# A change to a kernel

A Trainium2 kernel in Tile. Each change is traced through the code before it is run; then its result is given, and at the end why.

## The inputs

From the reference program:

~~~python
kernel_name = 'mk_cond_resid_d2_seqx_r2_c85c95'
~~~

The reference program's inputs, by name, type and shape:

~~~text
x: float32 [8, 512, 512]
cond_1024: float32 [8, 512]
L0_cond_base_layer: float32 [512, 512]
L0_cond_w1: float32 [512, 512]
L0_cond_b1: float32 [512]
L0_cond_w2: float32 [512, 8192]
L0_cond_b2: float32 [8192]
L0_cond_ln_g: float32 [512]
L0_cond_ln_b: float32 [512]
L1_cond_router_W: float32 [1024, 8]
L1_cond_router_bias: float32 [8]
L1_cond_w1: float32 [512, 1024]
L1_cond_w3: float32 [512, 1024]
L1_cond_w2: float32 [1024, 512]
L1_cond_W1e: float32 [8, 512, 512]
L1_cond_W2e: float32 [8, 512, 512]
~~~

## The kernel

This version passes the check below.

~~~python
from contextlib import ExitStack
import concourse.bass as bass
import concourse.tile as tile
from concourse import mybir
from concourse.masks import make_identity
from concourse._compat import with_exitstack
F32 = mybir.dt.float32
F16 = mybir.dt.float16
I32 = mybir.dt.int32
U32 = mybir.dt.uint32
AF = mybir.ActivationFunctionType
ALU = mybir.AluOpType
AX = mybir.AxisListType
P = 128
D = 512
NB = 8
NT = 32
NE = 8
HS = 1024
RANK = 8
NSLOT = 71
NFULL = 64
WHERE = 8
AHEAD = 1
PIECES = (1, 3, 4)
LATE = (2, 10)
ASIDE0 = (1, 3)
NST = 5
PRE = (0, 5, 3, 4, 1)
POST = (2, 6, 7)
LN_EPS = 1e-5
SX = 16.0
SBASE = 16.0
SXA = 64.0
SH = 64.0
SW = 1024.0
SZ = 4.0
SG = 0.25
PASSES = ((0, 0), (0, 1), (1, 0))
@with_exitstack
def cond_resid_kernel(
    ctx: ExitStack,
    tc: tile.TileContext,
    x: bass.AP,
    cond: bass.AP,
    base_layer: bass.AP,
    c_w1: bass.AP,
    c_b1: bass.AP,
    c_w2: bass.AP,
    c_b2: bass.AP,
    ln_g: bass.AP,
    ln_b: bass.AP,
    router_W: bass.AP,
    router_bias: bass.AP,
    s_w1: bass.AP,
    s_w3: bass.AP,
    s_w2: bass.AP,
    W1e: bass.AP,
    W2e: bass.AP,
    out: bass.AP,
):
    nc = tc.nc
    PSUM = bass.MemoryType.PSUM
    xf = x.flatten_outer_dims()
    cst = ctx.enter_context(tc.tile_pool(name="cst", bufs=1, side="left"))
    big = ctx.enter_context(tc.tile_pool(name="big", bufs=1, side="left"))
    dram = ctx.enter_context(tc.tile_pool(name="dram", bufs=1, space=bass.MemoryType.DRAM))
    ps = ctx.enter_context(tc.tile_pool(name="ps", bufs=1, space=PSUM))
    x2d = dram.tile([NT * P, 2 * D], F16, name="x2d")
    bd = dram.tile([NB * 4 * P, D], F32, name="bd")
    yd = dram.tile([NSLOT * P, D], F32, name="yd")
    def bank(tag, bufs, name, shape=(P, 512), dtype=F32):
        return ps.tile(list(shape), dtype, tag=tag, bufs=bufs, name=name)
    def split(hi, lo, src, scale):
        last = split_hi(hi, src, scale)
        split_lo(hi, lo, src, scale)
        return last
    def split_hi(hi, src, scale):
        return nc.scalar.activation(hi, src, AF.Copy, scale=scale)
    def split_lo(hi, lo, src, scale):
        nc.vector.scalar_tensor_tensor(lo, src, scale, hi, op0=ALU.mult, op1=ALU.subtract)
    def split_aside(hi, lo, src, scale):
        nc.scalar.activation(src, src, AF.Copy, scale=scale)
        nc.scalar.activation(hi, src, AF.Copy)
        nc.gpsimd.tensor_tensor(lo, src, hi, op=ALU.subtract)
    identF = cst.tile([P, P], F32, name="identF")
    make_identity(nc, identF)
    bias8 = cst.tile([P, NE], F32, name="bias8")
    s_all = cst.tile([P, NT, NE], F32, name="s_all")
    r16 = cst.tile([P, 4, 16], F16, name="r16")
    tb = cst.tile([P, NB, NE], F32, name="tb")
    sl = cst.tile([P, 2, NT], U32, name="sl")
    gate = cst.tile([P, 2, NT], F32, name="gate")
    ids = cst.tile([P, NSLOT], U32, name="ids")
    eidx = cst.tile([1, NSLOT + 1], I32, name="eidx")
    xt = big.tile([P, NB, 4, 2, 4, P], F16, name="xt")
    ws1 = big.tile([P, 2, 4, HS], F16, name="ws1")
    ws3 = big.tile([P, 2, 4, HS], F16, name="ws3")
    ws2 = big.tile([P, 2, 8, D], F16, name="ws2")
    wk = ctx.enter_context(tc.tile_pool(name="wk", bufs=1, side="left", reuse_waits="tile"))
    w2e = xt.rearrange("p e t h c m -> p e (t h c m)").rearrange("p e (h c o) -> p e h c o", h=2, c=4)
    room = [w[:, h].rearrange("p c n -> p (c n)")[:, k * 2048 : (k + 1) * 2048] for w in (ws1, ws3) for h in range(2) for k in range(2)]
    w2st, w2hl = room[:NST], [v.rearrange("p (h w) -> p h w", h=2) for v in room[NST:]]
    w2st = [v.bitcast(F32) for v in w2st]
    ws2v = ws2.rearrange("p a f o -> p (a f o)")
    y0a = ws2v[:, 4096:8192].bitcast(F32).rearrange("p (t o) -> p t o", t=4)
    def transposed(dst, src):
        return nc.sync.dma_start_transpose(dst, src)
    def stile(tag, bufs, name, shape=(P, D), dtype=F32):
        return wk.tile(list(shape), dtype, tag=tag, bufs=bufs, name=name)
    def shared_blocks(blocks):
        prev = None
        def second(lo, hi):
            b, f, a, py, _ = prev
            for t in range(lo, hi):
                for i, (ha, hw) in enumerate(PASSES):
                    nc.tensor.matmul(
                        py[t],
                        a[:, ha, t * P : (t + 1) * P],
                        ws2[:, hw, f, :],
                        start=(f == 0 and i == 0),
                        stop=(f == 7 and i == 2),
                    )
        def finished():
            b, f, _, py, finish = prev
            if f == 7:
                for t in range(4):
                    finish(b, t, py[t])
        py = None
        for b, xsrc, finish in blocks:
            for f in range(8):
                pp = []
                for i, w in enumerate((ws1, ws3)):
                    pp.append(bank(("p1", "p3")[i], 1, f"pp{b}_{f}_{i}"))
                    n = 0
                    for c in range(4):
                        for hw, hx in PASSES:
                            nc.tensor.matmul(
                                pp[i],
                                w[:, hw, c, f * P : (f + 1) * P],
                                xsrc[:, :, hx, c, :],
                                start=(n == 0),
                                stop=(n == 11),
                            )
                            n += 1
                    if i == 0:
                        s = stile("s", 2, f"s{b}_{f}")
                        mark["act"] = nc.scalar.activation(s, pp[0], AF.Silu, scale=1.0 / SW)
                    yield b, f, i
                mark["dve"] = nc.vector.tensor_tensor(s, pp[1], s, op=ALU.mult)
                a = stile("aT", 2, f"a{b}_{f}", (P, 2, D), F16)
                split(a[:, 0, :], a[:, 1, :], s, SG / SW)
                if prev is not None:
                    second(0, 2)
                    yield b, f, 2
                    second(2, 4)
                    finished()
                    yield b, f, 3
                if f == 0:
                    py = [bank("py", 4, f"py{b}_{t}") for t in range(4)]
                prev = (b, f, a, py, finish)
        yield None
        second(0, 4)
        finished()
    mark = {}
    KS = 1.0 / (SG * SW * 3.0)
    spot = cst.tile([P, 1], F32, name="spot")
    def warm_table(func, after=None):
        with tc.issue_after(after.ins) if after is not None else ExitStack():
            nc.scalar.activation(spot, identF[:, 0:1], func)
    rest = {}
    def preload(b, t):
        if t < 4 and b != PRE[-1]:
            rest[b, t] = wtile("xg", 3, f"rest{b}_{t}", (P, 2 * D), F16)
            r0 = b * 512 + t * P
            nc.sync.dma_start(rest[b, t], x2d[r0 : r0 + P, :])
    def finish_pre(b, t, py):
        r0 = b * 512 + t * P
        acc = stile("fx", 3, f"facc{b}_{t}")
        if b == PRE[-1]:
            if t % 2:
                nc.scalar.activation(acc, py, AF.Copy, scale=KS)
            else:
                nc.vector.tensor_scalar_mul(acc, py, KS)
        else:
            xh = rest.pop((b, t))
            nc.vector.scalar_tensor_tensor(acc, py, KS, xh[:, 0:D], op0=ALU.mult, op1=ALU.add)
            nc.vector.tensor_tensor(acc, acc, xh[:, D : 2 * D], op=ALU.add)
            preload(b, t + 3)
        nc.sync.dma_start(bd[r0 : r0 + P, :], acc)
    with ExitStack() as c12:
        p12 = c12.enter_context(tc.tile_pool(name="p12", bufs=1, side="right", reuse_waits="tile"))
        identH = p12.tile([P, P], F16, name="identH")
        nc.vector.tensor_copy(identH, identF)
        y0r = p12.tile([P, 2, 4, D], F32, name="y0r")
        def y0_of(b, t):
            if b == 0:
                return y0a[:, t, :]
            if b < 3:
                return y0r[:, b - 1, t, :]
            return early(b + 3)[:, t, :]
        b1sb = p12.tile([P, 4], F32, name="b1sb")
        rwsb = p12.tile([P, 8, NE], F32, name="rwsb")
        b2sb = p12.tile([P, 2, 4, RANK], F32, name="b2sb")
        bw = p12.tile([P, 2, 4, D], F16, name="bw")
        def early(b):
            v = xt[:, b].rearrange("p t h c m -> p (t h c m)").bitcast(F32)
            return v.rearrange("p (c o) -> p c o", c=4)
        def base_weights(c):
            st = early(5)[:, c, :]
            nc.sync.dma_start(st, base_layer[c * P : (c + 1) * P, :])
            d = st[:, c * P : (c + 1) * P]
            nc.vector.scalar_tensor_tensor(d, identF, 2.0, d, op0=ALU.mult, op1=ALU.add)
            split(bw[:, 0, c, :], bw[:, 1, c, :], st, SBASE)
        def x_load(b, h):
            xs = p12.tile([P, 2, D], F32, tag="stg", bufs=4, name=f"xs{b}_{h}")
            r0 = b * 512 + h * 256
            nc.sync.dma_start(xs, xf[r0 : r0 + 256, :].rearrange("(t p) c -> p t c", p=P))
            return xs
        def x_turn(b, t, xs):
            pt = bank("tr", 2, f"xp{b}_{t}", (P, 4, P))
            for c in range(4):
                nc.tensor.transpose(pt[:, c, :], xs[:, c * P : (c + 1) * P], identF)
            split(xt[:, b, t, 0], xt[:, b, t, 1], pt, SX)
        def x_block(b):
            for h in range(2):
                xs = x_load(b, h)
                for i in range(2):
                    x_turn(b, 2 * h + i, xs[:, i, :])
        def base_mm(po, b, t, stop, part=(0, 12)):
            for n in range(*part):
                hx, hb = PASSES[n % 3]
                nc.tensor.matmul(
                    po,
                    xt[:, b, t, hx, n // 3, :],
                    bw[:, hb, n // 3, :],
                    start=(n == 0),
                    stop=(stop and n == 11),
                )
        def base_block(b):
            for t in range(4):
                po = bank(("p1", "p3")[t % 2], 1, f"pb{b}_{t}")
                base_mm(po, b, t, True)
                nc.scalar.activation(y0_of(b, t), po, AF.Copy, scale=1.0 / (SX * SBASE))
        ones8 = p12.tile([NB, P], F32, name="ones8")
        nc.vector.memset(ones8, 1.0)
        four = early(6)[:, 0, 256 : 256 + NB]
        nc.vector.tensor_reduce(
            four, identF.rearrange("p (c m) -> p m c", c=4)[:, 0:NB, :], AX.X, ALU.add
        )
        opening = c12.enter_context(ExitStack())
        opening.enter_context(
            tc.manual_schedule(engines={mybir.EngineType.DVE, mybir.EngineType.Activation})
        )
        cond_sb = p12.tile([NB, D], F32, tag="x2", bufs=2, name="cond_sb")
        gb = w2hl[-1][:NB].rearrange("p h w -> p (h w)").bitcast(F32).rearrange("p (a d) -> p a d", a=2)
        warm_table(AF.Sqrt)
        for t in range(4):
            xs = p12.tile([P, D], F32, tag="stg", bufs=4, name=f"xs0_{t}")
            nc.sync.dma_start(xs, xf[t * P : (t + 1) * P, :])
            base_weights(t)
            if t == 0:
                nc.sync.dma_start(cond_sb, cond)
                nc.sync.dma_start(gb[:, 0, :], ln_g[None, :].to_broadcast([NB, D]))
                nc.sync.dma_start(gb[:, 1, :], ln_b[None, :].to_broadcast([NB, D]))
            x_turn(0, t, xs)
            if t == 2:
                cT = early(6)[:, 0, 0:256].rearrange("p (i c m) -> p i c m", i=2, c=4)
                nc.gpsimd.memset(cT, 0.0)
                pct = bank("py", 4, "pct", (P, 2, 4, NB))
                for i, src in enumerate((ae, cond_sb)):
                    for c in range(4):
                        nc.tensor.transpose(pct[:, i, c, :], src[:, c * P : (c + 1) * P], identF[:NB, :NB])
                nc.vector.tensor_copy(cT[:, :, :, 0:NB], pct)
            if t == 1:
                stats = p12.tile([NB, 6], F32, name="stats")
                nc.vector.bn_stats(stats, cond_sb)
                mv = p12.tile([NB, 2], F32, name="mv")
                nc.vector.bn_aggr(mv, stats)
                ve = p12.tile([NB, 1], F32, name="ve")
                nc.vector.tensor_scalar_add(ve, mv[:, 1:2], LN_EPS)
                rec = p12.tile([NB, 1], F32, name="rec")
                nc.vector.reciprocal(rec, ve)
                rs0 = p12.tile([NB, 1], F32, name="rs0")
                nc.scalar.activation(rs0, rec, AF.Sqrt)
                warm_table(AF.Gelu)
                tn = p12.tile([NB, 1], F32, name="tn")
                nc.vector.tensor_mul(tn, rs0, rs0)
                nc.vector.tensor_mul(tn, tn, ve)
                nc.vector.tensor_scalar(tn, tn, -0.5, 1.5, op0=ALU.mult, op1=ALU.add)
                rs = p12.tile([NB, 1], F32, name="rs")
                nc.vector.tensor_mul(rs, rs0, tn)
                ae = p12.tile([NB, D], F32, tag="x2", bufs=2, name="ae")
                nc.vector.tensor_scalar(ae, cond_sb, mv[:, 0:1], rs, op0=ALU.subtract, op1=ALU.mult)
                nc.vector.tensor_mul(ae, ae, gb[:, 0, :])
                nc.vector.tensor_add(ae, ae, gb[:, 1, :])
        w1st = early(7)
        for h in range(2):
            nc.sync.dma_start(
                w1st[:, 2 * h : 2 * h + 2, :],
                c_w1[h * 256 : (h + 1) * 256, :].rearrange("(c p) j -> p c j", p=P),
            )
        with nc.allow_non_contiguous_dma(reason="small vectors"):
            nc.sync.dma_start(b1sb, c_b1.rearrange("(c p) -> p c", p=P))
        phc = bank("py", 4, "phc")
        for c in range(4):
            nc.tensor.matmul(
                phc[32 * c : 32 * c + 32, :], cT[:, 0, c, :], w1st[:, c, :], start=True, stop=True
            )
        hc = p12.tile([P, D], F32, tag="x2", bufs=2, name="hc")
        nc.scalar.activation(hc, phc, AF.Copy)
        pht = bank("py", 4, "pht", (P, 4, NB))
        for j in range(4):
            nc.tensor.matmul(pht[:, j, :], hc[:, j * P : (j + 1) * P], four, start=True, stop=True)
        hF = p12.tile([P, 4, NB], F32, name="hF")
        opening.close()
        for j in range(4):
            nc.scalar.activation(hF[:, j, :], pht[:, j, :], AF.Gelu, bias=b1sb[:, j : j + 1])
        h16 = p12.tile([P, 4, 16], F16, name="h16")
        split(h16[:, :, 0:8], h16[:, :, 8:16], hF, SH)
        x_block(1)
        with nc.allow_non_contiguous_dma(reason="small vectors"):
            nc.sync.dma_start(rwsb, router_W.rearrange("(c p) e -> p c e", p=P))
            nc.sync.dma_start(b2sb, c_b2.rearrange("(a c p r) -> p a c r", a=2, p=P, r=RANK))
        nc.sync.dma_start(bias8, router_bias[None, :].to_broadcast([P, NE]))
        split(r16[:, :, 0:8], r16[:, :, 8:16], rwsb[:, 0:4, :], SW)
        ptl = bank("py", 4, "ptl", (NB, NE))
        for c in range(4):
            nc.tensor.matmul(
                ptl, cT[:, 1, c, 0:NB], rwsb[:, 4 + c, :], start=(c == 0), stop=(c == 3)
            )
        tl = p12.tile([NB, NE], F32, name="tl")
        nc.vector.tensor_copy(tl, ptl)
        tld = p12.tile([NB, NB, NE], F32, name="tld")
        nc.vector.tensor_tensor(
            tld,
            tl[:, None, :].to_broadcast([NB, NB, NE]),
            identF[:NB, :NB, None].to_broadcast([NB, NB, NE]),
            op=ALU.mult,
        )
        ptb = bank("py", 4, "ptb", (P, NB, NE))
        nc.tensor.matmul(ptb, ones8, tld, start=True, stop=True)
        nc.vector.tensor_copy(tb, ptb)
        pxw = [bank("py", 4, f"pxw{a}", (P, 4, RANK, 16)) for a in range(2)]
        xab = [p12.tile([P, NB, 4 * RANK], F32, tag="sz", bufs=6, name=f"xab{a}") for a in range(2)]
        xbp = p12.tile([P, NB, 4, P], F16, name="xbp")
        xap = p12.tile([P, NB, 4, 32], F16, name="xap")
        nc.gpsimd.memset(xap.rearrange("p b c m -> p (b c m)").bitcast(F32), 0.0)
        nc.gpsimd.memset(xbp.rearrange("p b c m -> p (b c m)").bitcast(F32), 0.0)
        xbt = p12.tile([P, NB, D], F16, name="xbt")
        def w2_piece(n):
            a, ch, kc = n // 16, (n // 4) % 4, n % 4
            st, wh = w2st[n % NST], w2hl[n % (8 - NST)]
            c0 = a * 4096 + ch * 1024
            nc.sync.dma_start(st, c_w2[kc * P : (kc + 1) * P, c0 : c0 + 1024])
            split(wh[:, 0, :], wh[:, 1, :], st, SW)
            for r in range(RANK):
                for hw in range(2):
                    nc.tensor.matmul(
                        pxw[a][:, ch, r, :],
                        wh[:, hw, :].rearrange("p (d r) -> p r d", r=RANK)[:, r, :],
                        h16[:, kc, :],
                        start=(ch == 0 and kc == 0 and r == 0 and hw == 0),
                        stop=(ch == 3 and kc == 3 and r == RANK - 1 and hw == 1),
                        skip_group_check=True,
                    )
        def w2_end(a):
            xr = p12.tile([P, 4 * RANK, NB], F32, tag="x2", bufs=2, name=f"xr{a}")
            nc.vector.tensor_reduce(
                xr, pxw[a].rearrange("p c r (h b) -> p (c r) b h", h=2), AX.X, ALU.add
            )
            nc.vector.scalar_tensor_tensor(
                xab[a].rearrange("p b m -> p m b"),
                xr,
                1.0 / (SH * SW),
                b2sb[:, a].rearrange("p c r -> p (c r)")[:, :, None].to_broadcast([P, 4 * RANK, NB]),
                op0=ALU.mult,
                op1=ALU.add,
            )
        def parts(a, dst, bs, lo):
            v = xab[a][:, bs].rearrange("p b (c r) -> p (b c) r", c=4)
            d = dst[:, bs].rearrange("p b c m -> p (b c) m")
            nc.scalar.activation(d[:, :, 0:8], v, AF.Copy, scale=SXA)
            nc.vector.scalar_tensor_tensor(
                d[:, :, lo : lo + 8], v, SXA, d[:, :, 0:8], op0=ALU.mult, op1=ALU.subtract
            )
            return d
        def xa_parts():
            d = parts(0, xap, slice(0, NB), 8)
            nc.vector.tensor_copy(d[:, :, 16:32], d[:, :, 0:16])
        def xb_parts(bs):
            d = parts(1, xbp, bs, 16)
            nc.vector.tensor_copy(d[:, :, 8:16], d[:, :, 0:8])
            nc.vector.tensor_copy(d[:, :, 24:32], d[:, :, 16:24])
            nc.vector.tensor_copy(d[:, :, 32:64], d[:, :, 0:32])
            nc.vector.tensor_copy(d[:, :, 64:128], d[:, :, 0:64])
        def xb_turn(b):
            pt = bank("tr", 2, f"xbtp{b}", (P, 4, P), F16)
            for c in range(4):
                nc.tensor.transpose(pt[:, c, :], xbp[:, b, c, :], identH)
            nc.vector.tensor_copy(xbt[:, b, :], pt.rearrange("p c o -> p (c o)"))
        szs = {}
        def lowrank_z(b, tag="tr", bufs=2):
            pz = bank(tag, bufs, f"pz{b}")
            for c in range(4):
                for q in range(4):
                    nc.tensor.matmul(
                        pz[32 * q : 32 * q + 32, :],
                        xap[:, b, c, :],
                        xt[:, b, :, q % 2, c, :],
                        start=(c == 0),
                        stop=(c == 3),
                    )
            szs[b] = sz = p12.tile([P, 512], F16, tag="sz", bufs=6, name=f"sz{b}")
            k = SZ / (SX * SXA)
            nc.scalar.activation(sz, pz, AF.Copy, scale=k)
            nc.vector.scalar_tensor_tensor(
                sz[64:, :], pz[64:, :], k, sz[64:, :], op0=ALU.mult, op1=ALU.subtract
            )
        for b in range(5):
            if b:
                x_block(b + 1)
            for n in range(8 * b - 1 if b else 0, 8 * b + 7):
                if n < 32:
                    w2_piece(n)
                    if n == 15:
                        w2_end(0)
                        xa_parts()
            base_block(b)
        def x2_begin(b, t, fused, po):
            nc.tensor.matmul(po, szs[b][:, t * P : (t + 1) * P], xbt[:, b, :], start=not fused, stop=True)
            if fused:
                return po, 1.0 / (SX * SBASE)
            x2 = p12.tile([P, D], F32, tag="x2", bufs=2, name=f"x2_{b}_{t}")
            nc.vector.scalar_tensor_tensor(
                x2, po, 1.0 / (SZ * SXA), y0_of(b, t), op0=ALU.mult, op1=ALU.add
            )
            return x2, 1.0
        def x2_end(b, t, x2, scale):
            xh = p12.tile([P, 2, D], F16, tag="x2h", bufs=4, name=f"x2h{b}_{t}")
            split_hi(xh[:, 0, :], x2, scale)
            if b == 0 and t in ASIDE0:
                nc.gpsimd.tensor_tensor(xh[:, 1, :], x2, xh[:, 0, :], op=ALU.subtract)
            else:
                split_lo(xh[:, 0, :], xh[:, 1, :], x2, scale)
            r0 = b * 512 + t * P
            xh = xh.rearrange("p h c -> p (h c)")
            mark["turn"] = transposed(xt[:, b, t].rearrange("p h c m -> p (h c) m"), xh)
            if b:
                nc.sync.dma_start(x2d[r0 : r0 + P, :], xh)
            else:
                stores.append((x2d[r0 : r0 + P, :], xh))
        stores = []
        def x2_tile(b, t, fused):
            po = bank("tr", 2, f"pl{b}_{t}")
            if fused:
                base_mm(po, b, t, False)
            x2_end(b, t, *x2_begin(b, t, fused, po))
        def scores(b):
            prt = bank("tr", 2, f"prt{b}", (P, 4, 16))
            for t in range(4):
                for c in range(4):
                    for hx in range(2):
                        nc.tensor.matmul(
                            prt[:, t, :],
                            xt[:, b, t, hx, c, :],
                            r16[:, c, :],
                            start=(c == 0 and hx == 0),
                            stop=(c == 3 and hx == 1),
                        )
            lg = s_all[:, 4 * b : 4 * b + 4, :]
            nc.vector.tensor_reduce(lg, prt.rearrange("p t (h e) -> p t e h", h=2), AX.X, ALU.add)
            nc.vector.scalar_tensor_tensor(
                lg,
                lg,
                1.0 / SW,
                tb[:, b : b + 1, :].to_broadcast([P, 4, NE]),
                op0=ALU.mult,
                op1=ALU.add,
            )
        def x_late(b, t):
            room = p12.tile([P, 2, D], F32, tag="stg", bufs=4, name=f"xs{b}_{t}")
            xs, xh = room[:, 0, :], room[:, 1, :].bitcast(F16).rearrange("p (h c) -> p h c", h=2)
            r0 = b * 512 + t * P
            nc.sync.dma_start(xs, xf[r0 : r0 + P, :])
            xlate[b, t] = xs, xh
        xlate = {}
        def x_late_split(b, t):
            xs, xh = xlate[b, t]
            split_aside(xh[:, 0, :], xh[:, 1, :], xs, SX)
        def x_late_turn(b, t):
            _, xh = xlate.pop((b, t))
            transposed(
                xt[:, b, t].rearrange("p h c m -> p (h c) m"), xh.rearrange("p h c -> p (h c)")
            )
        def load_shared(n):
            if n < 8:
                w, dst, c = (s_w1, ws1, n) if n < 4 else (s_w3, ws3, n - 4)
                src = w[c * P : (c + 1) * P, :]
                hi, lo = dst[:, 0, c, :], dst[:, 1, c, :]
                if n in (6, 7):
                    pieces = []
                    for i in range(2):
                        cols = slice(i * D, (i + 1) * D)
                        tag, bufs = ("fx", 3) if n == 6 or i == 0 else ("aT", 2)
                        st = stile(tag, bufs, f"wst{n}_{i}")
                        nc.sync.dma_start(st, src[:, cols])
                        pieces.append((hi[:, cols], lo[:, cols], st))
                    return pieces
                if n in (4, 5):
                    st = ws2v[:, (n - 4) * 2048 : (n - 3) * 2048].bitcast(F32)
                else:
                    st = p12.tile([P, 1024], F32, tag="stg", bufs=4, name=f"wst{n}")
                nc.sync.dma_start(st, src)
                return [(hi, lo, st)]
            st = p12.tile([P, 1024], F32, tag="stg", bufs=4, name=f"wst{n}")
            f = 2 * (n - 8)
            sv = st.rearrange("p (f o) -> p f o", f=2)
            nc.sync.dma_start(
                sv, s_w2[f * P : (f + 2) * P, :].rearrange("(f p) o -> p f o", p=P)
            )
            return [(ws2[:, 0, f : f + 2, :], ws2[:, 1, f : f + 2, :], sv)]
        def each(how, pieces):
            for hi, lo, st in pieces:
                how(*((hi,) if how is split_hi else (hi, lo)), st, SW)
        def base5(t, part=(0, 12)):
            if t == len(pls):
                pls.append(bank("py", 4, f"pl5_{t}"))
            base_mm(pls[t], 5, t, False, part)
        pls = []
        ctx.enter_context(tc.manual_schedule(engines={mybir.EngineType.PE}))
        with tc.manual_schedule(
            engines={mybir.EngineType.DVE, mybir.EngineType.Activation}
        ):
            ws = [load_shared(n) for n in range(8)]
            w2_end(1)
            each(split_aside, ws[2])
            xb_parts(slice(0, 1))
            lowrank_z(0)
            base5(0)
            xb_turn(0)
            each(split_hi, ws[0])
            each(split_aside, ws[3])
            base5(1, (0, 4))
            pl0 = [bank("p1", 1, "pl0_0"), bank("p3", 1, "pl0_1")]
            pl0 += [bank("tr", 2, f"pl0_{t}") for t in (2, 3)]
            each(split_lo, ws[0])
            x2s = [x2_begin(0, t, False, pl0[t]) for t in range(2)]
            for t in range(4):
                x2_end(0, t, *x2s.pop(0))
                if t < 2:
                    x2s.append(x2_begin(0, t + 2, False, pl0[t + 2]))
                if t == 1:
                    each(split_hi, ws[1])
            each(split_hi, ws[4])
            with tc.issue_after(mark["turn"].ins):
                for st in stores:
                    nc.sync.dma_start(*st)
            ws.append(load_shared(8))
            base5(1, (4, 12))
            each(split_lo, ws[1])
            each(split_lo, ws[4])
            base5(2)
            each(split_aside, ws[7])
            each(split, ws[5])
            base5(3)
            each(split, ws[6])
            warm_table(AF.Silu)
            lowrank_z(5)
            xb_parts(slice(1, NB))
            each(split, ws[8])
        def x2_block5():
            for t in range(4):
                x2_end(5, t, *x2_begin(5, t, True, pls[t]))
        order = (3, 4, 1, 2, 6, 7)
        steps = [[], [(xb_turn, 5), (xb_turn, 3)], [(x2_block5,), (scores, 0)]]
        steps += [[(lowrank_z, 3)]]
        for i, b in enumerate(order):
            steps += [[(x2_tile, b, t, b > 5)] for t in range(4)]
            steps[-1].append((scores, order[i - 1] if i else 5))
            if b != 7:
                steps[-2].append((lowrank_z, order[i + 1]))
                steps[-3].append((xb_turn, order[i + 1]))
        pieces = [load_shared(n) for n in range(9, 12)]
        slot = 0
        flow = shared_blocks([(b, xt[:, b], finish_pre) for b in PRE])
        slot_order = ctx.enter_context(ExitStack())
        slot_order.enter_context(tc.manual_schedule(engines={mybir.EngineType.Activation}))
        for _, f, place in flow:
            if pieces and slot in PIECES:
                each(split_aside, pieces.pop(0))
            for step, *args in steps.pop(0) if steps else ():
                step(*args)
            for k, act in enumerate((x_late, x_late_split, x_late_turn)):
                for i, b in enumerate((6, 7)):
                    t = slot - LATE[i] - 3 * k
                    if 0 <= t < 4:
                        act(b, t)
            slot += 1
            if (f, place) == (7, 3):
                break
        slot_order.close()
        assert not steps
    p3 = ctx.enter_context(tc.tile_pool(name="p3", bufs=1, side="right", reuse_waits="tile"))
    w1t = p3.tile([P, NE, 2, 4, D], F16, name="w1t")
    w1v = w1t.rearrange("p e h c o -> p e (h c o)")
    def wtile(tag, bufs, name, shape=(P, D), dtype=F32):
        return p3.tile(list(shape), dtype, tag=tag, bufs=bufs, name=name)
    def dispatch():
        spare = w1v[:, 6:8].rearrange("p e n -> p (e n)")
        A, B = (
            spare[:, n : n + 1024].bitcast(F32).rearrange("p (a n) -> p a n", a=2)
            for n in (5120, 6144)
        )
        C = spare[:, 7168:8192].rearrange("p (a n) -> p a n", a=4)
        made = [0]
        def scratch(n, dtype, c=w1v[:, 3]):
            k = n * (1 if dtype == F16 else 2)
            made[0] += k
            v = c[:, made[0] - k : made[0]]
            return v if dtype == F16 else v.bitcast(dtype)
        iotaI, tokI = scratch(P, I32), scratch(NT, I32)
        iotaF, tokF, iotaH = scratch(P, F32), scratch(NT, F32), scratch(P, F16)
        ones, tri = scratch(P, F16), scratch(P, F16)
        idf = scratch(2 * NT, F32).rearrange("p (t k) -> p t k", k=2)
        d8 = scratch(6 * NE, F32).rearrange("p (i e) -> p i e", e=NE)
        n8 = scratch(NE, I32)
        nc.gpsimd.iota(iotaI, pattern=[[1, P]], base=0, channel_multiplier=0)
        nc.gpsimd.iota(tokI, pattern=[[P, NT]], base=-2048, channel_multiplier=1)
        nc.vector.tensor_copy(iotaF, iotaI)
        nc.vector.tensor_copy(iotaH, iotaI)
        nc.vector.tensor_copy(tokF, tokI)
        nc.vector.memset(ones, 1.0)
        nc.gpsimd.affine_select(
            out=tri,
            in_=ones,
            compare_op=ALU.is_gt,
            fill=0.0,
            base=0,
            pattern=[[1, P]],
            channel_multiplier=-1,
        )
        cn, sc = A[:, 0, :], A[:, 1, :]
        slm, tmp = B[:, 0, :], B[:, 1, :]
        nc.scalar.activation(s_all, s_all, AF.Sigmoid)
        sel = A[:, 0, :].rearrange("p (t e) -> p t e", e=NE)
        nc.vector.tensor_tensor(
            sel, s_all, bias8[:, None, :].to_broadcast([P, NT, NE]), op=ALU.add
        )
        mx = A[:, 1, :].rearrange("p (t e) -> p t e", e=NE)
        ix = B[:, 0, :].rearrange("p (t e) -> p t e", e=NE).bitcast(U32)
        for t in range(NT):
            nc.vector.max(mx[:, t, :], sel[:, t, :])
            nc.vector.max_index(ix[:, t, :], mx[:, t, :], sel[:, t, :])
            if t % 8 == 7:
                yield
        nc.vector.tensor_copy(idf, ix[:, :, 0:2])
        te = lambda a: a.rearrange("p (t e) -> p t e", e=NE)
        et = lambda a: a.rearrange("p (e t) -> p e t", t=NT)
        for k in range(2):
            nc.vector.tensor_tensor(
                te(C[:, k, :]),
                iotaF[:, None, 0:NE].to_broadcast([P, NT, NE]),
                idf[:, :, k : k + 1].to_broadcast([P, NT, NE]),
                op=ALU.is_equal,
            )
        nc.vector.tensor_add(C[:, 2, :], C[:, 0, :], C[:, 1, :])
        for _ in range(4):
            yield
        pd = bank("tr", 2, "pd", (P, 2, 256))
        nc.tensor.matmul(pd[:, 0, :], tri, C[:, 2, :], start=True, stop=True)
        nc.tensor.matmul(pd[:, 1, :], ones, C[:, 2, :], start=True, stop=True)
        nc.vector.tensor_copy(et(cn), te(pd[:, 1, :]).rearrange("p t e -> p e t"))
        nc.vector.tensor_tensor_scan(sc, cn, cn, 0.0, op0=ALU.add, op1=ALU.max)
        yield
        send, ne, nt, tinc, adj = (d8[:, i, :] for i in range(5))
        nc.vector.tensor_copy(send, et(sc)[:, :, NT - 1])
        nc.vector.tensor_copy(ne[:, 0:1], send[:, 0:1])
        nc.vector.tensor_tensor(ne[:, 1:], send[:, 1:], send[:, : NE - 1], op=ALU.subtract)
        nc.vector.tensor_scalar_add(n8, ne, 127.0)
        nc.vector.tensor_single_scalar(n8, n8, 7, op=ALU.logical_shift_right)
        nc.vector.tensor_copy(nt, n8)
        nc.vector.tensor_tensor_scan(tinc, nt, nt, 0.0, op0=ALU.add, op1=ALU.max)
        nc.vector.tensor_tensor(adj, tinc, nt, op=ALU.subtract)
        nc.vector.scalar_tensor_tensor(adj, adj, 128.0, ne, op0=ALU.mult, op1=ALU.add)
        nc.vector.tensor_tensor(adj, adj, send, op=ALU.subtract)
        yield
        nc.vector.tensor_tensor(sc, sc, cn, op=ALU.subtract)
        nc.vector.tensor_tensor(
            et(sc), et(sc), adj[:, :, None].to_broadcast([P, NE, NT]), op=ALU.add
        )
        nc.vector.tensor_tensor(
            te(slm), te(pd[:, 0, :]), et(sc).rearrange("p e t -> p t e"), op=ALU.add
        )
        yield
        E = A.rearrange("p a (n k t) -> p (a n) k t", k=2, t=NT)
        slf, sk = E[:, 0], E[:, 1]
        qrf, den = E[:, 2:4], E[:, 4:6].rearrange("p a b t -> p (a b) t")
        qr = E[:, 6:8].bitcast(U32)
        for k in range(2):
            nc.vector.tensor_tensor(tmp, slm, C[:, k, :], op=ALU.mult)
            nc.vector.tensor_reduce(slf[:, k, :], te(tmp), AX.X, ALU.add)
        yield
        nc.vector.tensor_copy(sl, slf)
        nc.vector.tensor_single_scalar(qr[:, 0], sl, 7, op=ALU.logical_shift_right)
        nc.vector.tensor_single_scalar(qr[:, 1], sl, 127, op=ALU.bitwise_and)
        nc.vector.tensor_copy(qrf, qr)
        cmp = (
            B[0:1].rearrange("p a b -> p (a b)").bitcast(F16)[:, : NSLOT * NE]
        ).rearrange("p (j e) -> p j e", e=NE)
        nc.vector.tensor_tensor(
            cmp,
            iotaF[0:1, 0:NSLOT, None].to_broadcast([1, NSLOT, NE]),
            tinc[0:1, None, :].to_broadcast([1, NSLOT, NE]),
            op=ALU.is_ge,
        )
        ef = C[0:1, 3, :].bitcast(F32)[:, :NSLOT]
        nc.vector.tensor_reduce(ef, cmp, AX.X, ALU.add)
        nc.vector.tensor_scalar_min(eidx[:, :NSLOT], ef, float(NE - 1))
        nc.vector.tensor_copy(eidx[:, NSLOT:], tinc[0:1, NE - 1 : NE])
        yield
        rt = w1v[:, 4:6].rearrange("p e (n m) -> p (e n) m", m=P)
        qt = spare[:, : 2 * NT * NSLOT]
        qt = qt.rearrange("p (n j) -> p n j", j=NSLOT)
        H = NT // 4
        for k in range(2):
            for i in range(4):
                n0, ts = k * NT + i * H, slice(i * H, (i + 1) * H)
                nc.vector.tensor_tensor(
                    rt[:, n0 : n0 + H],
                    iotaH[:, None, :].to_broadcast([P, H, P]),
                    qrf[:, 1, k, ts, None].to_broadcast([P, H, P]),
                    op=ALU.is_equal,
                )
                yield
                q = qt[:, n0 : n0 + H]
                nc.vector.tensor_tensor(
                    q,
                    iotaH[:, None, :NSLOT].to_broadcast([P, H, NSLOT]),
                    qrf[:, 0, k, ts, None].to_broadcast([P, H, NSLOT]),
                    op=ALU.is_equal,
                )
                nc.vector.tensor_tensor(
                    q, q, tokF[:, ts, None].to_broadcast([P, H, NSLOT]), op=ALU.mult
                )
                yield
        for k in range(2):
            nc.vector.tensor_tensor(
                tmp, s_all.rearrange("p t e -> p (t e)"), C[:, k, :], op=ALU.mult
            )
            nc.vector.tensor_reduce(sk[:, k, :], te(tmp), AX.X, ALU.add)
        yield
        nc.vector.tensor_add(den[:, 0], sk[:, 0], sk[:, 1])
        nc.vector.tensor_scalar_add(den[:, 1], den[:, 0], 1e-9)
        nc.vector.reciprocal(den[:, 2], den[:, 1])
        nc.vector.tensor_single_scalar(den[:, 1], den[:, 0], 1e-9, op=ALU.is_gt)
        nc.vector.tensor_scalar(den[:, 3], den[:, 1], -0.5, 0.5, op0=ALU.mult, op1=ALU.add)
        nc.vector.tensor_mul(den[:, 2], den[:, 2], den[:, 1])
        for k in range(2):
            nc.vector.tensor_mul(gate[:, k, :], sk[:, k, :], den[:, 2])
            nc.vector.tensor_add(gate[:, k, :], gate[:, k, :], den[:, 3])
        nc.vector.tensor_scalar_mul(gate, gate, 1.0 / 3.0)
        for _ in range(6):
            yield
        pa = bank("tr", 2, "pa", (P, NSLOT))
        for n in range(2 * NT):
            nc.tensor.matmul(pa, rt[:, n], qt[:, n], start=(n == 0), stop=(n == 2 * NT - 1))
        nc.vector.tensor_scalar_add(ids, pa, 2048.0)
    def load_expert(src, dst, e, c):
        st = wtile("hT", 4, f"est{e}_{c}")
        nc.sync.dma_start(st, src[e, c * P : (c + 1) * P, :])
        split(dst[:, e, 0, c, :], dst[:, e, 1, c, :], st, SW)
    xgs, xts = {}, {}
    def gather(xg, j):
        nc.gpsimd.indirect_dma_start(
            out=xg,
            out_offset=None,
            in_=x2d,
            in_offset=bass.IndirectOffsetOnAxis(ap=ids[:, j : j + 1], axis=0),
        )
    def ex_gather(j):
        xgs[j] = wtile("xg", 3, f"xg{j}", (P, 2 * D), F16)
        gather(xgs[j], j)
    def ex_turn(j, xT):
        xts[j] = xT
        transposed(xT.rearrange("p h c m -> p (h c) m"), xgs.pop(j))
    for _ in range(3):
        next(flow)
    scores(7)
    sort = dispatch()
    loads = [(W1e, w1t, e, c) for e in range(3) for c in range(4)]
    loads += [(W2e, w2e, e, c) for e in POST for c in range(4)]
    tail = [(W1e, w1t, e, c) for e in range(3, NE) for c in range(4)]
    zero = wtile("hT", 4, "zero")
    nc.gpsimd.memset(zero, 0.0)
    nc.sync.dma_start(
        yd[NFULL * P :, :].rearrange("(n p) o -> p n o", p=P),
        zero[:, None, :].to_broadcast([P, NSLOT - NFULL, D]),
    )
    preload(PRE[0], 0)
    preload(PRE[0], 1)
    preload(PRE[0], 2)
    for at in flow:
        if at is None:
            break
        b, f, place = at
        if (b, f, place) == (PRE[-1], 7, 2):
            warm_table(AF.Gelu, mark["act"])
        if (b, f, place) == (PRE[-1], 6, 3):
            for j in range(2):
                ex_gather(j)
            ex_turn(0, wtile("hT", 4, "xgt0", (P, 2, 4, P), F16))
        if (f, place) == (7, 0):
            for t in range(3):
                preload(b, t)
        if next(sort, 0) == 0:
            loads += tail
            tail = []
        if f == 1 and place == 0 and b != PRE[0]:
            done = PRE[PRE.index(b) - 1]
            loads += [(W2e, w2e, done, c) for c in range(4)]
        if place in (1, 3) and loads:
            load_expert(*loads.pop(0))
    assert not tail
    loads += [(W2e, w2e, PRE[-1], c) for c in range(4)]
    while loads:
        load_expert(*loads.pop(0))
    def ex_mm(po, lhs, w, ev):
        n = 0
        for c in range(4):
            for hx, hw in PASSES:
                nc.tensor.matmul(
                    po,
                    lhs[:, hx, c, :],
                    w[:, bass.ds(ev, 1), hw, c, :].rearrange("p a o -> p (a o)"),
                    start=(n == 0),
                    stop=(n == 11),
                )
                n += 1
    LAG = 2
    hts, evs = {}, {}
    def ex_up(j, po, xT, g, hh, hT):
        evs[j] = nc.tensor.value_load(eidx[0:1, j : j + 1], min_val=0, max_val=NE - 1)
        ex_mm(po, xT, w1t, evs[j])
        nc.scalar.activation(g, po, AF.Gelu, scale=1.0 / SW)
        mark["act"] = split(hh[:, 0, :], hh[:, 1, :], g, 1.0)
        transposed(hT.rearrange("p h c m -> p (h c) m"), hh.rearrange("p h c -> p (h c)"))
    def ex_down(i, po, hT, y):
        ex_mm(po, hT, w2e, evs.pop(i))
        nc.scalar.activation(y, po, AF.Copy, scale=1.0 / SW)
        nc.sync.dma_start(yd[i * P : (i + 1) * P, :], y)
    def ex_first(j):
        ph = bank(("p1", "p3")[j % 2], 1, f"ph{j}")
        g = stile("s", 2, f"g{j}")
        hh = stile("fx", 3, f"hh{j}", (P, 2, D), F16)
        hts[j] = wtile("hT", 4, f"ht{j}", (P, 2, 4, P), F16)
        ex_up(j, ph, xts.pop(j), g, hh, hts[j])
    def ex_second(i):
        po = bank("py", 4, f"pe{i}")
        ex_down(i, po, hts.pop(i), stile("s", 2, f"y{i}"))
    def ex_x(j):
        if j == 2:
            xT = wtile("hT", 4, f"xgt{j}", (P, 2, 4, P), F16)
        else:
            xT = stile("aT", 2, f"xgt{j}", (P, 2, 4, P), F16)
        ex_turn(j, xT)
    more = nc.values_load(eidx[0:1, NSLOT : NSLOT + 1], min_val=NFULL, max_val=NSLOT)
    def ex_more():
        xg = wtile("xg", 3, "xgm", (P, 2 * D), F16)
        xT = stile("aT", 2, "xtm", (P, 2, 4, P), F16)
        hT = [wtile("hT", 4, f"htm{i}", (P, 2, 4, P), F16) for i in range(2)]
        g = stile("s", 2, "gm")
        hh = stile("fx", 3, "hhm", (P, 2, D), F16)
        y = stile("fx", 3, "ym")
        ph = [bank(t, 1, f"ph{t}m") for t in ("p1", "p3")]
        po = bank("py", 4, "pom")
        def some(lo, hi):
            for j in range(lo, hi + 1):
                if j < hi:
                    gather(xg, j)
                    transposed(xT.rearrange("p h c m -> p (h c) m"), xg)
                    ex_up(j, ph[j % 2], xT, g, hh, hT[j % 2])
                if j > lo:
                    ex_down(j - 1, po, hT[(j - 1) % 2], y)
        with tc.If(more > NFULL):
            some(NFULL, NFULL + 2)
            with tc.If(more > NFULL + 2):
                some(NFULL + 2, NSLOT)
    with tc.manual_schedule(engines={mybir.EngineType.Pool}):
        for j in range(NFULL + LAG):
            if j == WHERE:
                ex_more()
            if j + 2 < NFULL:
                ex_gather(j + 2)
            if j == 0:
                ex_x(1)
            if j + 2 < NFULL and j < AHEAD or j + 1 < NFULL and j > AHEAD:
                ex_x(j + 2 if j < AHEAD else j + 1)
            if j < NFULL:
                ex_first(j)
            if j == 0:
                for _ in flow:
                    pass
            if j == NFULL - 1:
                warm_table(AF.Silu, mark["act"])
            if j >= LAG:
                ex_second(j - LAG)
    np_ = len(POST)
    rows = w1v[:, np_:].rearrange("p e n -> p (e n)").bitcast(F32).rearrange(
        "p (n o) -> p n o", o=D
    )
    nrow = [0]
    def row():
        nrow[0] += 1
        return rows[:, 4 + (nrow[0] - 1) % (4 * (NE - np_) - 4), :]
    def fetch(n):
        ys = []
        if n // 4 in POST:
            acc = rows[:, n % 4, :]
        else:
            acc = row()
            nc.sync.dma_start(acc, bd[n * P : (n + 1) * P, :])
        if n // 4 in POST + PRE[-1:]:
            xh = row().bitcast(F16)
            nc.sync.dma_start(xh, x2d[n * P : (n + 1) * P, :])
            if n // 4 in POST:
                nc.gpsimd.tensor_tensor(acc, xh[:, 0:D], xh[:, D : 2 * D], op=ALU.add)
            else:
                nc.gpsimd.tensor_tensor(acc, acc, xh[:, 0:D], op=ALU.add)
                nc.gpsimd.tensor_tensor(acc, acc, xh[:, D : 2 * D], op=ALU.add)
        for k in range(2):
            y = row()
            nc.gpsimd.indirect_dma_start(
                out=y,
                out_offset=None,
                in_=yd,
                in_offset=bass.IndirectOffsetOnAxis(ap=sl[:, k, n : n + 1], axis=0),
            )
            ys.append(y)
        return n, acc, ys
    def add_experts(n, acc, ys):
        with tc.issue_after(mark["dve"].ins):
            for k in range(2):
                nc.vector.scalar_tensor_tensor(
                    acc, ys[k], gate[:, k, n : n + 1], acc, op0=ALU.mult, op1=ALU.add
                )
    def result(n, acc):
        nc.sync.dma_start(out[n * P : (n + 1) * P, :], acc)
    accs = {}
    def finish_post(b, t, py):
        n = b * 4 + t
        acc = accs.pop(n)
        nc.vector.scalar_tensor_tensor(acc, py, KS, acc, op0=ALU.mult, op1=ALU.add)
        result(n, acc)
    for i, b in enumerate(POST):
        for t in range(4):
            r0 = b * 512 + t * P
            transposed(
                w1v[:, i, t * 1024 : (t + 1) * 1024].rearrange("p (i m) -> p i m", m=P),
                x2d[r0 : r0 + P, :],
            )
    pre = [4 * b + t for b in PRE for t in range(4)]
    queue = pre[:6] + [4 * POST[0] + t for t in range(4)] + pre[6:14]
    queue += [4 * POST[1] + t for t in range(4)] + pre[14:]
    queue += [4 * POST[2] + t for t in range(4)]
    turned = [w1v[:, i].rearrange("p (t h c m) -> p t h c m", t=4, h=2, c=4) for i in range(3)]
    fetched = []
    places = 0
    for at in shared_blocks([(b, turned[i], finish_post) for i, b in enumerate(POST)]):
        if at is None:
            continue
        places += 1
        if places % 2 == 0 and queue and (len(queue) > 4 or places > 68):
            fetched.append(fetch(queue.pop(0)))
        if places % 2 == 1 and (len(fetched) > 3 or fetched and not queue):
            n, acc, ys = fetched.pop(0)
            add_experts(n, acc, ys)
            if n // 4 in POST:
                accs[n] = acc
            else:
                result(n, acc)
    assert not queue and not fetched
_INS = [
    "x",
    "cond_1024",
    "L0_cond_base_layer",
    "L0_cond_w1",
    "L0_cond_b1",
    "L0_cond_w2",
    "L0_cond_b2",
    "L0_cond_ln_g",
    "L0_cond_ln_b",
    "L1_cond_router_W",
    "L1_cond_router_bias",
    "L1_cond_w1",
    "L1_cond_w3",
    "L1_cond_w2",
    "L1_cond_W1e",
    "L1_cond_W2e",
]
_OUTS = [((NT * P, D), "float32")]
def kernel(**inputs):
    import numpy as _np
    import concourse.bacc as _bacc
    import concourse.tile as _tile
    from concourse import mybir as _mybir
    from concourse.bass_utils import run_bass_kernel_spmd as _run
    nc = _bacc.Bacc("TRN2", target_bir_lowering=False, num_devices=1)
    arrays, args = {}, []
    for name in _INS:
        a = _np.ascontiguousarray(inputs[name])
        arrays[f"in_{name}_dram"] = a
        args.append(
            nc.dram_tensor(
                f"in_{name}_dram", a.shape, _mybir.dt.from_np(a.dtype), kind="ExternalInput"
            ).ap()
        )
    for i, (shape, dtype) in enumerate(_OUTS):
        dt = _mybir.dt.from_np(_np.dtype(dtype))
        args.append(nc.dram_tensor(f"out_{i}_dram", shape, dt, kind="ExternalOutput").ap())
    with _tile.TileContext(nc) as tc:
        cond_resid_kernel(tc, *args)
    r = _run(nc, [arrays], core_ids=[0])
    return r.results[0]["out_0_dram"].reshape(NB, NT * P // NB, D)
~~~

## The check

Each version is built for the chip and then run in the instruction-level simulator with its race detector on. The run must end, and the outputs must be finite and agree with the reference within bounds. A version can fail by a data race, a semaphore race, a deadlock, NaN or inf, wrong values, a read of memory that it has not written, or a refusal by the build. The simulator fills memory that was never written with NaN and refuses most reads of bytes that still belong to an earlier tile. Tile gives a tile its slot at its first write; tiles of one tag take their slots in the order in which the code first writes them, while other ready work may be reordered; a deadlock over slots is found when the kernel is built.

## Change 1, to the kernel above

~~~diff
--- before.py
+++ after.py
@@ -22,6 +22,7 @@
 NFULL = 64
 WHERE = 8
 AHEAD = 1
+LAST, CUT = 2, 5
 PIECES = (1, 3, 4)
 LATE = (2, 10)
 ASIDE0 = (1, 3)
@@ -237,11 +238,14 @@
                     start=(n == 0),
                     stop=(stop and n == 11),
                 )
-        def base_block(b):
-            for t in range(4):
-                po = bank(("p1", "p3")[t % 2], 1, f"pb{b}_{t}")
-                base_mm(po, b, t, True)
-                nc.scalar.activation(y0_of(b, t), po, AF.Copy, scale=1.0 / (SX * SBASE))
+        def base_tile(b, t, part=(0, 12)):
+            if part[0] == 0:
+                i = (4 * b + t) % 3
+                pbs[b, t] = pbx if i == 2 else bank(("p1", "p3")[i], 1, f"pb{b}_{t}")
+            base_mm(pbs[b, t], b, t, True, part)
+            if part[1] == 12:
+                nc.scalar.activation(y0_of(b, t), pbs.pop((b, t)), AF.Copy, scale=1.0 / (SX * SBASE))
+        pbs = {}
         ones8 = p12.tile([NB, P], F32, name="ones8")
         nc.vector.memset(ones8, 1.0)
         four = early(6)[:, 0, 256 : 256 + NB]
@@ -316,7 +320,8 @@
         opening.close()
         for j in range(4):
             nc.scalar.activation(hF[:, j, :], pht[:, j, :], AF.Gelu, bias=b1sb[:, j : j + 1])
-        h16 = p12.tile([P, 4, 16], F16, name="h16")
+        h16 = p12.tile([P, 4, 32], F16, name="h16")
+        nc.gpsimd.memset(h16.rearrange("p c m -> p (c m)").bitcast(F32), 0.0)
         split(h16[:, :, 0:8], h16[:, :, 8:16], hF, SH)
         x_block(1)
         with nc.allow_non_contiguous_dma(reason="small vectors"):
@@ -341,7 +346,16 @@
         ptb = bank("py", 4, "ptb", (P, NB, NE))
         nc.tensor.matmul(ptb, ones8, tld, start=True, stop=True)
         nc.vector.tensor_copy(tb, ptb)
-        pxw = [bank("py", 4, f"pxw{a}", (P, 4, RANK, 16)) for a in range(2)]
+        pxr = bank("py", 4, "pxr", (P, 2, 4, 2, 4, NB))
+        pxw = {}
+        pbx = bank("py", 4, "pbx")
+        parts16 = p12.tile([P, 2, NB], F32, name="parts16")
+        nc.vector.tensor_reduce(
+            parts16,
+            identF.rearrange("p (w r q b) -> p r b w q", w=2, r=2, b=NB),
+            AX.XY,
+            ALU.add,
+        )
         xab = [p12.tile([P, NB, 4 * RANK], F32, tag="sz", bufs=6, name=f"xab{a}") for a in range(2)]
         xbp = p12.tile([P, NB, 4, P], F16, name="xbp")
         xap = p12.tile([P, NB, 4, 32], F16, name="xap")
@@ -354,24 +368,27 @@
             c0 = a * 4096 + ch * 1024
             nc.sync.dma_start(st, c_w2[kc * P : (kc + 1) * P, c0 : c0 + 1024])
             split(wh[:, 0, :], wh[:, 1, :], st, SW)
-            for r in range(RANK):
-                for hw in range(2):
-                    nc.tensor.matmul(
-                        pxw[a][:, ch, r, :],
-                        wh[:, hw, :].rearrange("p (d r) -> p r d", r=RANK)[:, r, :],
-                        h16[:, kc, :],
-                        start=(ch == 0 and kc == 0 and r == 0 and hw == 0),
-                        stop=(ch == 3 and kc == 3 and r == RANK - 1 and hw == 1),
-                        skip_group_check=True,
-                    )
+            if kc == 0:
+                pxw[a, ch] = bank("py", 4, f"pxw{a}_{ch}")
+            px = pxw[a, ch]
+            wv = wh.rearrange("p w (d s r) -> p w s d r", s=2, r=4)
+            for q in range(4):
+                nc.tensor.matmul(
+                    px[32 * q : 32 * q + 32, :],
+                    h16[:, kc, :],
+                    wv[:, q // 2, q % 2],
+                    start=(kc == 0),
+                    stop=(kc == 3),
+                )
+            if kc == 3:
+                sb = p12.tile([P, 4, P], F32, tag="x2", bufs=2, name=f"xw{a}_{ch}")
+                nc.scalar.activation(sb.rearrange("p r d -> p d r"), px.rearrange("p (d r) -> p d r", r=4), AF.Copy)
+                for r in range(4):
+                    nc.tensor.matmul(pxr[:, a, ch, :, r, :], sb[:, r, :], parts16, start=True, stop=True)
         def w2_end(a):
-            xr = p12.tile([P, 4 * RANK, NB], F32, tag="x2", bufs=2, name=f"xr{a}")
-            nc.vector.tensor_reduce(
-                xr, pxw[a].rearrange("p c r (h b) -> p (c r) b h", h=2), AX.X, ALU.add
-            )
             nc.vector.scalar_tensor_tensor(
                 xab[a].rearrange("p b m -> p m b"),
-                xr,
+                pxr[:, a].rearrange("p c s r b -> p (c s r) b"),
                 1.0 / (SH * SW),
                 b2sb[:, a].rearrange("p c r -> p (c r)")[:, :, None].to_broadcast([P, 4 * RANK, NB]),
                 op0=ALU.mult,
@@ -426,7 +443,8 @@
                     if n == 15:
                         w2_end(0)
                         xa_parts()
-            base_block(b)
+            for t in range(4 if b < 4 else LAST):
+                base_tile(b, t)
         def x2_begin(b, t, fused, po):
             nc.tensor.matmul(po, szs[b][:, t * P : (t + 1) * P], xbt[:, b, :], start=not fused, stop=True)
             if fused:
@@ -537,11 +555,12 @@
             each(split_aside, ws[2])
             xb_parts(slice(0, 1))
             lowrank_z(0)
-            base5(0)
+            for t in range(LAST, 3):
+                base_tile(4, t)
             xb_turn(0)
             each(split_hi, ws[0])
             each(split_aside, ws[3])
-            base5(1, (0, 4))
+            base_tile(4, 3, (0, CUT))
             pl0 = [bank("p1", 1, "pl0_0"), bank("p3", 1, "pl0_1")]
             pl0 += [bank("tr", 2, f"pl0_{t}") for t in (2, 3)]
             each(split_lo, ws[0])
@@ -557,7 +576,9 @@
                 for st in stores:
                     nc.sync.dma_start(*st)
             ws.append(load_shared(8))
-            base5(1, (4, 12))
+            base_tile(4, 3, (CUT, 12))
+            base5(0)
+            base5(1)
             each(split_lo, ws[1])
             each(split_lo, ws[4])
             base5(2)
~~~

### Trace

1. Hunks in order.
 - Constants `LAST, CUT = 2, 5`.
 - `base_block` becomes `base_tile(b, t, part)`: banks rotate over `p1`, `p3` and a held tile `pbx` by `(4*b+t) % 3`, and a tile may be computed in two parts.
 - `h16` grows to `[P, 4, 32]` F16 with a Pool memset.
 - Two `pxw` tiles become `pxr` (tag `py`), a dict of `pxw{a}_{ch}` tiles (tag `py`), `pbx` (tag `py`), and a constant `parts16`.
 - `w2_piece`: four matmuls per piece into 32-partition strips, then an evacuation to `sb` (tag `x2`) and four matmuls into `pxr`.
 - `w2_end` reads `pxr` directly and loses its reduce.
 - The block loop does only `LAST` tiles of block 4.
 - In the manual section, tiles 2 and 3 of block 4 take the places of `base5(0)` and the first part of `base5(1)`. The second part of tile 3 follows `load_shared(8)`, then `base5(0)` and `base5(1)`.

2. New matmul operands in `w2_piece`. `wh` is `[P, 2, 1024]`. `wh.rearrange("p w (d s r) -> p w s d r", s=2, r=4)` has d=128, so `wv[:, q // 2, q % 2]` is `[P, 128, 4]`, 512 columns. Stationary `h16[:, kc, :]` is 32 columns of F16. The output `px[32*q : 32*q+32, :]` is 32 partitions by 512 fp32, one bank, starting at 0/32/64/96. Each strip is its own quadrant, so does `start` of q=1 clear the bits of q=0? The Trainium skill's PSUM page limits the zero region to the bank times the written quadrants, so the four groups are independent. Closed.

3. `h16` bytes 16..31 of each `kc`: who writes them? `nc.gpsimd.memset(h16.rearrange("p c m -> p (c m)").bitcast(F32), 0.0)` covers 128 F16 columns as 64 words, then `split` overwrites 0:8 and 8:16. Overlapping writes on one tile are ordered by Tile. Nothing is unwritten.

4. Meaning of `parts16`. `identF` with p = 64w + 32r + 8q + b, summed over w and q, gives 1 at column (r, b) for each such partition. Strip q of `w2_piece` is w = q // 2, s = q % 2, hence p = 64w + 32s + row, and rows 0:8 hold hi, 8:16 lo, 16:32 zero. Summing w and the row groups gives every hi/lo product per (s, b). `pxr[:, a, ch, :, r, :]` is `[P, 2, 8]`, matching `parts16`. The original column `(d r)` with r in 0..7 becomes s*4 + r, and `"p c s r b -> p (c s r) b"` restores c*8 + r. Values agree.

5. `pxr` groups: every matmul is a single group with `start=True, stop=True` on its own columns. A later `start` clears bits but not data, and none of those columns is accumulated again. Its size is 2·4·2·4·8 = 512 fp32, one bank. Closed. `w2_end` has one PSUM input on VectorE and one from SBUF, which is allowed.

6. `sb`: `[P, 4, P]` F32 is 2 KiB per partition, the same as `cond_sb` in tag `x2`, so the slot does not grow. ScalarE reads all of `px` after `kc == 3`, and all 128 partitions have been written by the four strips. `h16` adds 128 bytes and `parts16` 64. Closed.

7. `py` slots, four of them. First writes in order: `pxw0_0` at n=0, `pxr` at n=3, `pxw0_1` at n=4, `pbx` at base tile (0, 2). `pxw` tiles are freed by the ACT copy at their fourth piece. At most `pxr`, `pbx` and two `pxw` tiles are held. `pxr` ends at `w2_end(1)`. `pbx` is used for (4b+t) % 3 == 2, the last being 4·4+1 = 17, in the loop with `LAST = 2`. So `pl5_0..3` find four slots afterwards. No cycle here.

8. Banks for block-4 tiles: t=0 gives 16 % 3 = 1, `p3`; t=1 gives 17 % 3 = 2, `pbx`; t=2 gives 18 % 3 = 0, `p1`; t=3 gives 19 % 3 = 1, `p3`. Tags `p1` and `p3` have one buffer each.

9. Whole tiles: base tile (4, 2) runs to n=12 and is read by its activation before the next `p1` tile, `pl0_0`, is written. `pl0_0` waits only on an earlier ACT instruction. This closes.

10. Tile (4, 3): `base_tile(4, 3, (0, CUT))` makes `pb4_3` on `p3` and runs n = 0..4. No activation follows, since `part[1] == 12` is false. The next lines are `pl0 = [bank("p1", 1, "pl0_0"), bank("p3", 1, "pl0_1")]` and `x2s = [x2_begin(0, t, False, pl0[t]) for t in range(2)]`. The t=1 call writes `pl0_1`, also on `p3`. Is `p3` free at that point?

11. `pb4_3` is released only after all its accessors, which include matmuls n = 5..11 and the activation. Both come from `base_tile(4, 3, (CUT, 12))`, which stands after the whole x2 loop and after `ws.append(load_shared(8))`. So `pl0_1` cannot get its slot until those instructions have gone.

12. May the scheduler move the second part ahead of the `pl0_1` matmul? PE is under `ctx.enter_context(tc.manual_schedule(engines={mybir.EngineType.PE}))`, entered just before this section, so PE keeps code order: the `pl0_1` matmul precedes n = 5..11. That is a cycle: the `pl0_1` matmul waits for the release of `pb4_3`, whose remaining matmuls stand behind it on the same queue.

13. Is there a second check independent of PE? ACT is under manual order too. `x2_end(0, 1, ...)` puts `split_hi(xh[:, 0, :], x2, scale)` on ACT, which needs the x2 sum from `pl0_1`. The activation that empties `pb4_3` is later on ACT. The same cycle closes through ACT, even if PE were free.

14. Before the change the split tile was `base5(1, (0, 4))` on tag `py`, which had slots spare and no overlap with `p1` or `p3`, so holding it open across the x2 steps cost nothing. The constant `CUT` itself is harmless: n = 0 carries `start`, n = 11 carries `stop`, and the bits stay between the parts. It is the bank that is wrong for the interval.

15. Remaining places. `y0_of(4, t)` writes `early(7)`; its reader `x2_begin(4, ...)` comes later in code, and `x_late_turn(7, t)` overwrites that block only from slot 16 on, so Tile orders both. `base5(0)` and `base5(1)` now both precede `x2_block5`, as their users require. `pbs.pop` matches each insertion. No further fault.

16. Weighing: the new matmul layout and its constants hold; the slot cycle on `p3` between `pb4_3` and `pl0_1` depends on no timing and appears when slots are allotted, so it should be met at build time, before any simulated value. The forecast is a deadlock.

Verdict before the run: it deadlocks (chance of passing: 4 in 100).

### Result

The version deadlocked.

~~~text
DeadlockException: Deadlock detected!
Tile pl0_1_1020 (needed by I-1027, InstMatmult from kernel.py::449) is waiting for a slot of tag 'p3' of pool 'ps' (bufs=1); all of that tag's slots are held by pb4_3_1013.
Tile wst11_1168 (needed by I-1169, InstDMACopy from kernel.py::537) is waiting for a slot of tag 'stg' of pool 'p12' (bufs=4); all of that tag's slots are held by wst10_1166, wst1_943, wst8_1058, wst9_1164.
If the tiles on a line above must be live at the same time, raise bufs= for their tag or give some of them another tag.
  line 1042, in kernel: with _tile.TileContext(nc) as tc:
~~~

## Trying a fix

Steps 10 to 13 found this: `pb4_3_1013` holds the one `p3` slot that `pl0_1_1020` needs for I-1027. The `wst11` line follows, as `wst1_943` awaits a later `each(split_lo, ws[1])`. The split tile needs a bank outside `p1` and `p3`; `pbx` is idle after tile (4, 1).

~~~diff
--- before.py
+++ after.py
@@ -242,5 +242,5 @@
             if part[0] == 0:
                 i = (4 * b + t) % 3
-                pbs[b, t] = pbx if i == 2 else bank(("p1", "p3")[i], 1, f"pb{b}_{t}")
+                pbs[b, t] = pbx if i == 2 or (b, t) == (4, 3) else bank(("p1", "p3")[i], 1, f"pb{b}_{t}")
             base_mm(pbs[b, t], b, t, True, part)
             if part[1] == 12:
~~~

With tile (4, 3) in `pbx`, `p3` is free once the activation of tile (4, 0) has read it, so `pl0_1` gets its slot. The new risk is `py`: `pbx` now lives until the second part's activation, but `pl5_0` to `pl5_3` are all first written later in PE order, and `pxr` and the `pxw` tiles end earlier. No other group uses that bank between the parts. Values from the new strip layout are still unrun. Chance of passing: 88 in 100.

The patched version passed the check.

The run confirms that the deadlock, its `wst11` line included, is gone and that the values of the whole version agree; the patched version was not run on a chip. The patch cures the fault for the check. It keeps the split and gives up only early release of `pbx`, which now holds a `py` slot until tile (4, 3) is emptied. By the same reasoning, moving `base_tile(4, 3, (CUT, 12))` ahead of the line `x2s = [x2_begin(0, t, False, pl0[t]) for t in range(2)]` would also remove the cycle, at the cost of the split; that was not run.

## Why change 1 failed

The rule is in the code and the message: a tag with bufs=1 holds one live tile, and a tile gives up its slot only after its last accessor. Where an engine keeps code order, work on it that needs the slot must not stand ahead of those accessors on that same engine. Before the change, `base_block` finished each `p1` or `p3` tile before the next one of that tag, and the split group of block 5 lay in `py`.

On a chip. The build stops while the instructions are being ordered, so no program exists and nothing reaches a chip.

The trace in hindsight. The forecast was right, by the true cause. Steps 8 and 10 to 12 decided it. One slip is in step 3, outside the cause: the part of `h16` left at zero is columns 16..31 of each `kc`, not bytes 16..31, and its conclusion stands. Steps 12 and 13 rest on `manual_schedule` keeping code order, whose definition is not printed; the deadlock message agrees with it. The result bears out step 16: the cycle is met while the build allots slots. The trace did not foresee the `wst11` line, which went away with the first cycle. The patched version retains the `w2_piece`, `pxr` and `parts16` code, so the closures of steps 2 to 6 agree with its pass.

To carry over. When a tile's computation is split in two with other work between, evaluate its tag for that exact tile and check whether the tiles first written in between need more slots of that tag than it has spare. If they do, and an engine that keeps code order has the second part behind work that needs such a tile, this closes a cycle.
